# A change to a kernel

A Trainium2 kernel in raw Bass. Each change is traced through the code before it is run; then its result is given, and at the end why.

## The kernel

This version passes the check below. Parts that the changes do not touch are left out, as marked.

~~~python
from contextlib import ExitStack
import numpy as np
import concourse.bass as bass
from concourse import mybir
ALU = mybir.AluOpType
ACT = mybir.ActivationFunctionType
F32 = mybir.dt.float32
F16 = mybir.dt.float16
BF16 = mybir.dt.bfloat16
I32 = mybir.dt.int32
U32 = mybir.dt.uint32
AX_X = mybir.AxisListType.X
P = 128
B, L, D = 16, 512, 128
NT = L // P
H, HD = 16, 8
G = H // 4
MROW = 4 * HD
HP = H // 2
NR0, TOPK, ED = 16, 4, 64
NC = 1 + NR0 * ED // P
KVW = 2 * D + 1 + NR0
E1, F1 = 8, 512
FC = F1 // P
CAP = B * L + P
NTILE = B * NT + E1
RING = 4
SL = 5
U = 6
NTAB = NTILE + U
EPS = 1e-5
EPS_Z = 1e-4
BIG = 256.0
# ... lines 34 to 41 stand in the diff
    t = np.zeros((P, int(KO[-1])), f)
    def put(k, v):
        t[:, KO[k]:KO[k + 1]] = v
    i = np.arange(P)
    put(K_ID, np.eye(P))
    row = i[:, None] % 64 + 64 * np.arange(2)[None, :]
    upper = np.where(i[None, None, :] > row[:, :, None], -1e10, 0.0)
    lower = np.where(i[None, None, :] < row[:, :, None], -1e10, 0.0)
    put(K_NEG, np.stack([upper, lower], 1).reshape(P, 4 * P))
    put(K_EYE, i[:, None] % 64 == np.arange(64)[None, :])
    put(K_BD, (i[:, None] // HD == i[None, :] // HD))
    put(K_BH, (i[:, None] // HD == np.arange(H)[None, :]))
    put(K_T, i[:, None] + P * np.arange(NT)[None, :])
    put(K_TRI, (i[:, None] < i[None, :]))
    put(K_ONE, 1.0)
    idx = (f(np.pi / 2) * np.arange(1, L + 1, dtype=f) / f(L)).astype(f)
    put(K_SINB, np.sin(idx).astype(f)[None, :])
    put(K_COSB, np.cos(idx).astype(f)[None, :])
    sc = np.stack([np.sin(idx).reshape(NT, P).T, np.cos(idx).reshape(NT, P).T], 1).astype(f)
    put(K_SC, sc.reshape(P, 2 * NT))
    inv = (f(1.0) / np.power(f(10000.0), np.arange(0, HD, 2, dtype=f) / f(HD))).astype(f)
    ang = (np.arange(L, dtype=f)[None, :] * inv[(i % HD) // 2][:, None]).astype(f)
    put(K_RC, np.cos(ang))
    put(K_RS, np.sin(ang) * np.where(i % 2 == 0, -1.0, 1.0)[:, None])
    put(K_E, np.concatenate([np.arange(E1) * CAP, E1 - np.arange(E1), np.arange(E1 + 1)])[None, :].astype(f))
    put(K_J, np.arange(NTAB)[None, :])
    return t
# ... lines 69 to 72 left out
SLOTS = [[(0, 0, 0, 0), (1, 1, 0, 0)], [(0, 2, 0, 0), (1, 3, 0, 0)],
# ... lines 74 to 77 left out
NS = SL * G
VALUES = {1: (0, 1), 3: (2, 3), 4: (4,)}
# ... lines 80 to 86 left out
FIRST = placed(
    stats0=[-57.35],
    norm0=[-49.85],
    xnT0=[-47.65],
    kvr=[-46, -45.65, -45.5, -44.4],
    up=[-43, -40.85, -39.8, -38.8, -38.75, -36.4, -36.15, -35.2, -35],
    q=[-41.75],
    kv=[-41.6],
    route0=[-43.7],
    gate=[-41.3],
    attn0=[-40.4],
    gT=[-40.05],
    at0T=[-39.05])
SECOND = placed(
    down=[-34.9, -33.5, -33.2, -30.9, -30.85, -30.2, -29.3, -28.65, -27.8],
    gated=[-36.55, -35, -34.1, -33.5, -33.05, -32.45, -29.9, -28.6],
    x1=[-27.4],
    stats1=[-26.25],
    norm1=[-25.65],
    xnT1=[-25.1],
    rope=[-24.3, -23.3],
    parts=[-23.55, -22.35],
# ... lines 109 to 114 left out
    sort=[-18.25, -17.5, -14.95, -13.45])
ATTENTION = placed(
    score=[0, 0.1, 1.45, 3.05, 7.4, 8.2, 9.25, 10.3, 12.35, 13.05, 13.85, 14.05, 14.6, 14.7, 15.2, 15.35, 15.75,
# ... lines 118 to 122 left out
    value=[1.45, 7.5, 9.7, 12.65, 13.95, 14.35, 14.95, 15.65, 17, 19.2, 20.15, 20.2],
    sums=[14.4, 20.45],
    heads=[14.85, 21.25],
    mT=[22.85],
# ... lines 127 to 132 stand in the diff
def tile(n):
    return TILE0 + STEP * n
LAST += [(tile(n) + 0.05, "load", n + U) for n in range(NTILE - U)]
LAST += [(tile(n - 1) - 0.5, "staged", n) for n in range(NTILE)] + [(tile(n - 1) + 0.3, "rows", n) for n in range(NTILE)]
LAST += [(tile(n - 1) - 0.15, "turned", n) for n in range(NTILE)] + [(tile(n), "hidden", n) for n in range(NTILE)]
# ... lines 138 to 144 stand in the diff
FREED = {
    "xnT0": ("xnT0", 1), "kvr": ("kvr", NT), "up": ("up", NC), "q": ("q", 1), "kv": ("kv", 1), "attn0": ("at0", 1),
    "gT": ("gT", 1), "at0T": ("at0T", 1), "x1": ("x1", 1), "xnT1": ("xl", 1), "logits": ("logits", 1),
    "rope": ("rope", 2), "v": ("vst", 1), "heads": ("heads", 2), "ranks": ("base", 1), "mrows": ("mrow", G), "mT": ("mT", 1), "out": ("x2", 1),
}
TWO = ("attn0", "rope")
def banks(order):
# ... lines 152 to 154 left out
        at = turns.pop(0)
# ... lines 156 to 160 left out
    for stage in order:
        name, b, i = stage
        if name in ("max", "score"):
            work[stage] = [(snext, free[snext])]
            free[snext] = ("max", b * G * NU + i + 1) if name == "max" else ("exp", b * NS + i + 1)
# ... lines 166 to 198 left out
SEMS = once(
    "xnT0_mm kvr_mm up_mm q_mm kv_mm attn0_mm gT_mm at0T_mm downs y_mm xnT1_mm logits_mm qk_mm v_mm ranks_mm "
    "m_mm max_mm score_mm pv oT_mm mT_mm out_mm xsT_mm h_mm yo_mm "
# ... lines 202 to 209 stand in the diff
def place(nc, ctx, io):
    m = Memory()
    def sb(name, shape, dt=F32, where=ctx):
        return where.enter_context(nc.sbuf_tensor(name, shape, dt))
    m.X = sb("X", [P, B * NT, D])
    m.kc = sb("kc", [P, int(KO[-1])])
    m.base = sb("base", [P, E1])
    m.token = sb("token", [P, NT])
    m.zeros = sb("zeros", [P, D + 2])
    m.qp = [sb(f"qp{i}", [P, HP, L], F16) for i in range(2)]
    m.kp = [sb(f"kp{i}", [P, HP, L], F16) for i in range(2)]
    flow = sb("flow", [P, 2 * NT * H * VW + RING * 2 * L])
    m.vst = [flow[:, i * NT * H * VW:(i + 1) * NT * H * VW].rearrange("p (t h c) -> p t h c", t=NT, h=H) for i in range(2)]
    m.pt = flow[:, 2 * NT * H * VW:].rearrange("p (r c) -> p r c", r=RING)
    m.wo1 = sb("wo1", [P, D])
    m.eyeb = sb("eyeb", [P, P // 2], BF16)
    m.identh = sb("identh", [P, P], F16)
    m.negb = sb("negb", [P, 2, 2, P], BF16)
    m.nm = sb("nm", [P, 2, NT, 4])
    m.mt = sb("mt", [P, 2, NT, P], F16)
# ... lines 230 to 234 left out
    early = sb("early", [P, NC * L + (NC - 1) * L])
    m.hid = early[:, 0:NC * L].rearrange("p (c l) -> p c l", c=NC)
    m.share = early[:, NC * L:]
# ... lines 238 to 240 left out
    m.qs = m.share[:, NT * KVW + 2 * L:NT * KVW + 4 * L].rearrange("p (s l) -> p s l", s=2)
    m.gates = m.share.rearrange("p (c l) -> p c l", c=NC - 1)
    with ExitStack() as side:
        m.wq = sb("wq", [P, D], where=side)
        m.wkv = sb("wkv", [P, KVW], where=side)
        m.bkv = sb("bkv", [P, KVW], where=side)
        m.wo = sb("wo", [P, D], where=side)
        m.up = sb("up", [P, NC * P], where=side)
        m.down = sb("down", [P, NC, D], where=side)
        m.cols = sb("cols", [P, 2], where=side)
        m.qk16 = sb("qk16", [P, 4 * D], F16, side)
        m.v16 = sb("v16", [P, D], F16, side)
        m.o16 = sb("o16", [P, D], F16, side)
        m.rw1 = sb("rw1", [P, E1], where=side)
        m.rb1 = sb("rb1", [P, E1], where=side)
        m.trib = sb("trib", [P, P], BF16, side)
        m.oneb = sb("oneb", [P, P], BF16, side)
        m.neghalf = sb("neghalf", [P, NT], where=side)
# ... lines 259 to 269 left out
        m.parts = sb("parts", [P, 2, L], F16, side)
        m.at0 = sb("at0", [P, NT, H, HD], where=side)
        m.at0T = sb("at0T", [P, L], where=side)
        m.sm = sb("sm", [P, 3, NT], where=side)
        m.e0 = sb("e0", [P, NT, NR0], where=side)
        m.px = sb("px", [P, NT, NR0 + NSENT], where=side)
# ... lines 276 to 279 left out
        m.gT = m.yT[0:NR0, :]
# ... lines 281 to 296 left out
    m.jr = sb("jr", [P, 4, NTAB])
    m.ji = sb("ji", [P, 3, NTAB], I32)
# ... lines 299 to 302 left out
    both = m.w1s[:, :, :].rearrange("p w f -> p (w f)")[:, 0:2 * (E1 + 1) * NTAB].rearrange("p (k e j) -> p k e j", k=2, j=NTAB)
# ... lines 304 to 308 left out
    m.relay = [nc.dram_tensor("relay_" + n, [H, k, HD, L], F16, kind="Internal").ap() for n, k in (("q", 2), ("k", 3))]
    m.gate_d = nc.dram_tensor("gate_rows", [NR0, L], F32, kind="Internal").ap()
    m.xs_d = nc.dram_tensor("xs", [(E1 + 1) * CAP, D + 2], F32, kind="Internal").ap()
    m.x2_d = nc.dram_tensor("x2", [B * L, D], F32, kind="Internal").ap()
    m.x_d = io["x"].rearrange("b (t p) d -> p b t d", p=P)
    m.x2_b = m.x2_d.rearrange("(b t p) d -> p b t d", t=NT, p=P)
    m.out_d = io["out"].rearrange("b (t p) d -> p b t d", p=P)
    m.out_r = io["out"].rearrange("b l d -> (b l) d")
    m.PV = 4
    return m
# ... lines 319 to 325 stand in the diff
    pe = nc.tensor
    ident = const(m, K_ID)
    def bank(stage, n=0):
# ... lines 329 to 331 left out
        return m.PS[:, i, :]
    def turn(ps, src, done):
        for t in range(NT):
# ... lines 335 to 340 stand in the diff
        if t == 0:
            pe.wait_ge(s["xnT0"], b + 1)
        ps = bank(("kvr", b, t))
        pe.matmul(ps[:, 0:KVW], m.xnT[0][:, t * P:(t + 1) * P], m.wkv[:, :], start=True, stop=True).then_inc(s["kvr_mm"], 1)
# ... lines 345 to 354 stand in the diff
        pe.wait_ge(s["ks"], NT * (b + 1))
        ps = bank(("kv", b, i))
        for sc in range(2):
# ... lines 358 to 361 left out
    def attn0(b, i):
        pe.wait_ge(s["kv"], b + 1)
        pe.wait_ge(s["qs"], b + 1)
        got = [bank(("attn0", b, i), n) for n in range(2)]
        for t in range(NT):
            for sc in range(2):
                ins = pe.matmul(got[t // 2][:, t % 2 * 256:t % 2 * 256 + D + H], m.qs[:, sc, t * P:(t + 1) * P],
                                m.kvm[:, sc, :], start=(sc == 0), stop=(sc == 1))
        ins.then_inc(s["attn0_mm"], 1)
    def gT(b, i):
        pe.wait_ge(s["gate"], b + 1)
        ps = bank(("gT", b, i))
        for t in range(NT):
            ins = pe.transpose(ps[0:NR0, t * P:(t + 1) * P], m.gate[:, t, :], ident)
        ins.then_inc(s["gT_mm"], 1)
    def at0T(b, i):
        pe.wait_ge(s["at0"], b + 1)
# ... lines 379 to 384 stand in the diff
        else:
            pe.wait_ge(s["gated"], b * (NC - 1) + c)
        pe.matmul(m.acc, m.down[:, c, :], m.hid[:, c, :], start=(c == 0), stop=False)
        if c == NC - 1:
            pe.matmul(m.acc, m.wo[:, :], m.at0T[:, :], start=False, stop=True).then_inc(s["downs"], 1)
# ... lines 390 to 392 left out
    def xnT1(b, i):
        pe.wait_ge(s["norm1"], b + 1)
        turn(bank(("xnT1", b, i)), lambda t: m.xn[1][:, t, 0:D], "xnT1_mm")
    def logits(b, i):
        pe.wait_ge(s["xh"], b + 1)
        ps = bank(("logits", b, i))
        for t in range(NT):
            ins = pe.matmul(ps[:, t * E1:(t + 1) * E1], m.xnT[1][:, t * P:(t + 1) * P], m.rw1[:, :], start=True, stop=True)
        ins.then_inc(s["logits_mm"], 1)
    def rope(b, n):
        pe.wait_ge(s["xl"], b + 1)
        for sw in range(2):
            ps = bank(("rope", b, n), sw)
            w = m.qk16[:, (2 * n + sw) * D:(2 * n + sw + 1) * D]
            pe.matmul(ps, w, m.xh, start=True, stop=False)
            pe.matmul(ps, w, m.xl, start=False, stop=True).then_inc(s["qk_mm"], 1)
    def v(b, i):
        ps = bank(("v", b, i))
        for t in range(NT):
            o = ps[:, t * P:(t + 1) * P]
            pe.matmul(o, m.xh[:, t * P:(t + 1) * P], m.v16[:, :], start=True, stop=False)
# ... lines 414 to 419 stand in the diff
            o = ps[:, t * E1:(t + 1) * E1]
            for r in range(t):
                ins = pe.matmul(o, m.oneb[:, :], m.ohb[:, r, :], start=(r == 0), stop=(t == NT and r == NT - 1))
            if t < NT:
                ins = pe.matmul(o, m.trib[:, :], m.ohb[:, t, :], start=(t == 0), stop=True)
# ... lines 425 to 430 left out
    def head(tensor, b, h, columns):
        at = 64 * (h % 2)
        return tensor[b % 2][at:at + MROW + 2, h // 2, columns]
    def masks(ps, places, side, done):
        for half in range(2):
            for k in range(2):
                first, last = places[k][0] // P, places[k][-1] // P
                o = ps[:, k, :].rearrange("p (a c) -> p a c", c=P)[:, first:last + 1:max(last - first, 1), 64 * half:64 * half + 64]
                rows = slice(64 * k, 64 * k + 64)
                ins = pe.matmul(o, m.negb[rows, side, half, :],
                                m.eyeb[rows, :].unsqueeze(1).to_broadcast([64, len(places[k]), 64]),
                                start=False, stop=(half == 1), skip_group_check=True)
        ins.then_inc(s[done], 1)
# ... lines 444 to 449 stand in the diff
            w = (qt + 1) * P
            pe.matmul(ps[:, k, o:o + w], head(m.qp, b, 4 * g + h, slice(qt * P, (qt + 1) * P)),
                      head(m.kp, b, 4 * g + h, slice(0, w)), start=(o == 0), stop=False, skip_group_check=True)
        masks(ps, [[o + qt * P for bank, _, qt, o in MAXIMA[n] if bank == k] for k in range(2)], 1, "max_mm")
    def mrows(b, g):
        pe.wait_ge(s["mparts"], b * G + g + 1)
        ps = bank(("mrows", b, g)).bitcast(F16)
        for t in range(NT):
            ins = pe.transpose(ps[:, t * P:(t + 1) * P], m.mt[:, g % 2, t, :], m.identh[:, :])
        ins.then_inc(s["m_mm"], 1)
    def scores(b, u):
# ... lines 461 to 463 left out
        ps = score_banks(("score", b, u))
        for k, j, kt, o in sorted(SLOTS[u % SL], key=lambda part: part[3]):
            h = 4 * g + j
            ins = pe.matmul(ps[:, k, o:o + L - kt * P], head(m.kp, b, h, slice(kt * P, (kt + 1) * P)),
                            head(m.qp, b, h, slice(kt * P, L)), start=(o == 0), stop=True, skip_group_check=True)
        ins.then_inc(s["score_mm"], 1)
    def value(b, u):
        g = u // SL
        pe.wait_ge(s["kept"], b * NS + u + 1)
        if u == 1:
            pe.wait_ge(s["vst"], b + 1)
        half = b * 2 + g // 2
        if u % (2 * SL) == 1 and half:
            pe.wait_ge(s["oT"], half)
        parts = [(n, *part) for n in VALUES[u % SL] for part in SLOTS[n]]
# ... lines 479 to 500 left out
    def hidden(_, n):
# ... lines 502 to 504 left out
        at = work[("hidden", 0, n)][0][0]
# ... lines 506 to 509 left out
    def outputs(_, n):
        if n == 0:
            pe.wait_ge(s["d_w2"], 16)
# ... lines 513 to 515 left out
        for c in range(FC):
            ins = pe.matmul(ps[:, 0:D], m.act1[:, n % 2, c * P:(c + 1) * P], m.w2[:, bass.ds(off + c * D, D)],
                            start=(c == 0), stop=(c == FC - 1))
        ins.then_inc(s["yo_mm"], 1)
# ... lines 520 to 527 stand in the diff
def scalar_program(nc, m, s, order, work):
    act = nc.scalar
    def wk(stage, n=0):
        return m.PS[:, work[stage][n][0], :]
    def xnT0(b, i):
        act.wait_ge(s["xnT0_mm"], b + 1)
        act.copy(m.xnT[0][:, :], wk(("xnT0", b, i))).then_inc(s["xnT0"], 1)
    def up(b, c):
        act.wait_ge(s["up_mm"], b * NC + c + 1)
        if c == 0 and b:
            act.wait_ge(s["downs"], b)
        act.activation(m.hid[:, c, :], wk(("up", b, c)), ACT.Gelu).then_inc(s["up"], 1)
    def q(b, i):
        act.wait_ge(s["q_mm"], b + 1)
        if b:
            act.wait_ge(s["qs"], b)
        act.activation(m.qT[:, :], wk(("q", b, i)), ACT.Relu, bias=m.cols[:, 0:1]).then_inc(s["q"], 1)
    def route0(b, i):
        act.wait_ge(s["sub0"], b + 1)
        act.activation(m.e0[:, :, :], m.e0[:, :, :], ACT.Exp).then_inc(s["e0"], 1)
    def gT(b, i):
# ... lines 549 to 551 left out
        act.copy(m.gT, wk(("gT", b, i))[0:NR0, :]).then_inc(s["gT"], 1)
    def at0T(b, i):
        act.wait_ge(s["at0T_mm"], b + 1)
        act.copy(m.at0T[:, :], wk(("at0T", b, i))).then_inc(s["at0T"], 1)
    def down(b, c):
        if c == NC - 1:
            act.wait_ge(s["downs"], b + 1)
            act.wait_ge(s["d_gate"], 16 * (b + 1))
            act.activation(m.yT[:, :], wk(("down", b, 0)), ACT.Identity, bias=m.cols[:, 1:2]).then_inc(s["yT"], 1)
    def xnT1(b, i):
        act.wait_ge(s["xnT1_mm"], b + 1)
        ps = wk(("xnT1", b, i))
        act.copy(m.xh, ps)
        act.copy(m.xnT[1][:, :], ps).then_inc(s["xh"], 1)
    def parts(b, n):
        act.wait_ge(s["rotated"], 2 * b + n + 1)
        if b:
            act.wait_ge(s["d_relay" + "qk"[n]], 16 * (2 + n) * b)
# ... lines 570 to 576 stand in the diff
            to = m.vst[b % 2][:, :, :, 16 * half:16 * half + HD].rearrange("p t (g j) d -> p t g j d", j=4)
            ins = act.copy(to[:, :, half::2, :, :], src.rearrange("p t g (j d) -> p t g j d", d=HD))
        ins.then_inc(s["vst"], 1)
    def route1(b, i):
        act.wait_ge(s["sub1"], b + 1)
        act.activation(m.e1[:, :, :], m.e1[:, :, :], ACT.Exp).then_inc(s["e1"], 1)
    def mrows(b, g):
        act.wait_ge(s["m_mm"], b * G + g + 1)
        ps = wk(("mrows", b, g)).bitcast(F16)
        for k in range(2):
            for x in range(2):
                at = 64 * k + 32 * x
                ins = act.copy(m.qp[b % 2][64 * k + MROW:64 * k + MROW + 2, 2 * g + x, :], ps[at:at + 2, 0:L])
        ins.then_inc(s["mrow"], 1)
    def scores(b, u):
        n = b * NS + u
# ... lines 593 to 595 left out
        i = work[("score", b, u)][0][0]
        act.activation(m.pt[:, n % RING, :], m.PS[:, i:i + 2, :].rearrange("p k c -> p (k c)"), ACT.Exp,
                       scale=1.0 / SCALE).then_inc(s["exp"], 1)
    def sums(b, i):
# ... lines 600 to 602 left out
        act.copy(m.oT[:, :], m.PS[:, m.PV, :]).then_inc(s["oT"], 1)
    def mT(b, i):
        act.wait_ge(s["mT_mm"], b + 1)
        act.copy(m.mT[:, :], wk(("mT", b, i))).then_inc(s["mT"], 1)
    def staged(_, n):
        if n == 0:
            act.wait_ge(s["tables"], 1)
            act.wait_ge(s["d_w1"], 16)
# ... lines 611 to 613 left out
        act.copy(m.w1s[:, n % WS, :], m.w1[:, bass.ds(off, 2 * F1)]).then_inc(s["staged"], 1)
    def turned(_, n):
        act.wait_ge(s["xsT_mm"], n + 1)
        if n >= 2:
            act.wait_ge(s["h_mm"], n - 1)
        act.copy(m.xsT[:, n % 2, :], wk(("turned", 0, n))[:, 0:P]).then_inc(s["xsT"], 1)
    def hidden(_, n):
        act.wait_ge(s["h_mm"], n + 1)
# ... lines 622 to 638 stand in the diff
def vector_program(nc, m, s, order, work):
    dve = nc.vector
    chain = [0]
    def wk(stage, n=0):
# ... lines 643 to 645 left out
    def then(ins):
        chain[0] += 1
        ins.then_inc(s["chain"], 1)
        dve.wait_ge(s["chain"], chain[0])
    def stats(n, b):
        xt = m.X[:, b * NT:(b + 1) * NT, :]
# ... lines 652 to 659 left out
    def normalize(n, b):
        xt = m.X[:, b * NT:(b + 1) * NT, :]
        dve.wait_ge(s[f"rstd{n}"], b + 1)
        for t in range(NT):
            ins = dve.tensor_scalar(m.xn[n][:, t, 0:D], xt[:, t, :], m.mv[:, n, t, 0:1], m.rstd[:, n, t:t + 1],
# ... lines 665 to 671 stand in the diff
        if b:
            dve.wait_ge(s["xnT0_mm"], b)
        normalize(0, b)
    def norm1(b, i):
        if b:
            dve.wait_ge(s["xnT1_mm"], b)
            dve.wait_ge(s["d_sorted"], 16 * NT * b)
        normalize(1, b)
    def kvr(b, t):
        dve.wait_ge(s["kvr_mm"], b * NT + t + 1)
        if t == 0 and b:
            dve.wait_ge(s["gated"], (NC - 1) * b)
        dve.tensor_tensor(m.kvr[:, t, :], wk(("kvr", b, t))[:, 0:KVW], m.bkv[:, :], ALU.add).then_inc(s["kvr"], 1)
        dve.wait_ge(s["kvr"], b * NT + t + 1)
        for sc in range(2):
            ins = dve.tensor_scalar(m.ks[:, t, sc, :], m.kvr[:, t, 0:D], 0.0,
                                    const(m, K_SC)[:, sc * NT + t:sc * NT + t + 1], ALU.max, ALU.mult)
        ins.then_inc(s["ks"], 1)
    def kv(b, i):
# ... lines 691 to 694 left out
        for sc in range(2):
            dve.tensor_tensor(m.kvm[:, sc, 0:D], ps[:, sc * 256:sc * 256 + D], const(m, K_BD), ALU.mult)
            ins = dve.tensor_scalar(m.kvm[:, sc, D:], const(m, K_BH), ps[:, sc * 256 + D:sc * 256 + D + 1], None, ALU.mult)
        ins.then_inc(s["kv"], 1)
    def shifted(src, width, ex, done):
        then(dve.tensor_reduce(m.sm[:, 0, :], src, AX_X, ALU.max))
        dve.tensor_tensor(ex, src, m.sm[:, 0, :].unsqueeze(2).to_broadcast([P, NT, width]),
                          ALU.subtract).then_inc(s[done], 1)
    def shares(ex, width, out):
        then(dve.tensor_reduce(m.sm[:, 1, :], ex, AX_X, ALU.add))
        then(dve.reciprocal(m.sm[:, 2, :], m.sm[:, 1, :]))
        return dve.tensor_tensor(out, ex, m.sm[:, 2, :].unsqueeze(2).to_broadcast([P, NT, width]), ALU.mult)
    def route0(b, i):
        dve.wait_ge(s["kvr"], NT * (b + 1))
# ... lines 709 to 714 stand in the diff
            ins = dve.max(m.top[:, t, :], m.px[:, t, 0:NR0])
        then(ins)
        then(dve.memset(m.top[:, :, TOPK:], -1.0))
        alone()
        for t in range(NT):
            ins = dve.match_replace(m.rest[:, t, :], m.top[:, t, :], m.px[:, t, :], 0.0)
# ... lines 721 to 723 left out
        dve.tensor_tensor(m.gate[:, :, :], m.px[:, :, 0:NR0], m.rest[:, :, 0:NR0], ALU.subtract).then_inc(s["gate"], 1)
    def attn0(b, i):
        got = [wk(("attn0", b, i), n) for n in range(2)]
        dve.wait_ge(s["attn0_mm"], b + 1)
        for n in range(2):
            o = got[n].rearrange("p (t c) -> p t c", t=2)
            ins = dve.tensor_scalar(m.den[:, 2 * n:2 * n + 2, :], o[:, :, D:D + H], EPS_Z, None, ALU.max)
# ... lines 731 to 734 left out
        for n in range(2):
            o = got[n].rearrange("p (t c) -> p t c", t=2)[:, :, 0:D].rearrange("p t (h d) -> p t h d", h=H)
# ... lines 737 to 739 left out
    def x1(b, i):
        xt = m.X[:, b * NT:(b + 1) * NT, :]
        dve.wait_ge(s["y_mm"], b + 1)
        dve.tensor_tensor(xt, xt, wk(("x1", b, i)).rearrange("p (t d) -> p t d", t=NT), ALU.add).then_inc(s["x1"], 1)
    def stats1(b, i):
        dve.wait_ge(s["x1"], b + 1)
        stats(1, b)
    def xnT1(b, i):
        dve.wait_ge(s["xh"], b + 1)
        dve.tensor_tensor(m.xl, wk(("xnT1", b, i)), m.xh, ALU.subtract).then_inc(s["xl"], 1)
    def logits(b, i):
        dve.wait_ge(s["logits_mm"], b + 1)
        dve.tensor_tensor(m.lg1[:, :, :], wk(("logits", b, i))[:, 0:NT * E1].rearrange("p (t e) -> p t e", t=NT),
                          m.rb1[:, :].unsqueeze(1).to_broadcast([P, NT, E1]), ALU.add).then_inc(s["logits"], 1)
    def rope(b, n):
# ... lines 755 to 757 left out
        dve.tensor_tensor(m.ra[:, :], wk(("rope", b, n), 0), const(m, K_RC), ALU.mult)
        dve.wait_ge(s["qk_mm"], 2 * (2 * b + n) + 2)
        dve.tensor_tensor(m.rb[:, :], wk(("rope", b, n), 1), const(m, K_RS), ALU.mult).then_inc(s["rope"], 1)
    def parts(b, n):
        dve.wait_ge(s["high"], 2 * b + n + 1)
        if b:
# ... lines 764 to 769 stand in the diff
        dve.wait_ge(s["e1"], b + 1)
        if b:
            dve.wait_ge(s["d_sorted"], 16 * NT * b)
# ... lines 773 to 775 left out
        desc = m.kc[:, int(KO[K_E]) + E1:int(KO[K_E]) + 2 * E1].unsqueeze(1).to_broadcast([P, NT, E1])
        then(dve.tensor_tensor(m.rk[:, :, :], m.p1[:, :, :], m.s1[:, 3, :].unsqueeze(2).to_broadcast([P, NT, E1]),
# ... lines 778 to 782 left out
        first = m.s1[:, 4, :].unsqueeze(2).to_broadcast([P, NT, E1])
        dve.tensor_tensor(m.ohb[:, :, :], first, desc, ALU.is_equal)
        dve.tensor_tensor(m.oh[:, :, :], first, desc, ALU.is_equal).then_inc(s["onehot"], 1)
    def ranks(b, i):
# ... lines 787 to 791 left out
        dve.tensor_tensor(m.base[:, :], m.base[:, :], ps[:, NT * E1:(NT + 1) * E1], ALU.add).then_inc(s["base"], 1)
        then(dve.tensor_tensor(m.rk[:, :, :], m.rk[:, :, :], m.oh[:, :, :], ALU.mult))
        dve.tensor_scalar(m.token[:, :], m.token[:, :], float(L), None, ALU.add)
        then(dve.tensor_reduce(m.s1[:, 2, :], m.rk[:, :, :], AX_X, ALU.add))
        if b:
            dve.wait_ge(s["d_sorted"], 16 * NT * b)
        dve.tensor_copy(m.xn[1][:, :, D], m.token[:, :])
        dve.tensor_copy(m.slotu[:, :], m.s1[:, 2, :]).then_inc(s["slots"], 1)
    def maxima(b, i):
        g, n = divmod(i, NU)
# ... lines 802 to 807 left out
        elif n < 4:
# ... lines 809 to 812 left out
            dve.tensor_reduce(nm[:, 1, :].rearrange("p (c k) -> p k c", k=2),
                              ps.rearrange("p k (c q) -> p k c q", c=2), AX_X, ALU.max,
                              negate=True).then_inc(s["max"], 1)
# ... lines 816 to 822 stand in the diff
        dve.tensor_scalar(mt[:, :, :, :, 0], nm, 1.0 / BIG, None, ALU.mult)
        then(dve.tensor_scalar(m.nms[:, :, :, :], nm, 1.0 / BIG, None, ALU.mult))
        dve.tensor_tensor(mt[:, :, :, :, 1], m.nms[:, :, :, :], mt[:, :, :, :, 0],
                          ALU.subtract).then_inc(s["mparts"], 1)
    def heads(b, i):
# ... lines 828 to 831 left out
        then(dve.reciprocal(m.rsum[:, :, :], o[:, :, :, HD]))
        if i == 0 and b:
            dve.wait_ge(s["mT_mm"], b)
        r = m.rsum[:, :, :].unsqueeze(3).to_broadcast([P, NT, 8, HD])
        dve.tensor_tensor(m.merged[:, :, i, :, :], o[:, :, :, 0:HD], r, ALU.mult).then_inc(s["heads"], 1)
    def out(b, i):
        xt = m.X[:, b * NT:(b + 1) * NT, :]
        ps = wk(("out", b, i)).rearrange("p (t d) -> p t d", t=NT)
        dve.wait_ge(s["out_mm"], b + 1)
        if b < B - LATE:
            dve.tensor_tensor(xt, xt, ps, ALU.add).then_inc(s["x2"], 1)
        else:
            dve.wait_ge(s["d_x1"], 16 * (b - (B - LATE) + 1))
            dve.tensor_copy(xt, ps).then_inc(s["x2"], 1)
    def tables(_, k):
# ... lines 847 to 852 left out
        if k == 0:
            dve.wait_ge(s["vst"], B)
            dve.wait_ge(s["d_sorted"], 16 * NT * B)
            dve.tensor_copy(ti[:, 0, 0:E1], m.base[:, :]).then_inc(s["rowzero"], 1)
# ... lines 857 to 887 left out
    def hidden(_, n):
        at = work[("hidden", 0, n)][0][0]
# ... lines 890 to 892 left out
        dve.scalar_tensor_tensor(out=m.tanh[:, n % 2, :], in0=m.tanh[:, n % 2, :], scalar=1.0, in1=m.PS[:, at, :],
                                 op0=ALU.add, op1=ALU.mult).then_inc(s["silu"], 1)
# ... lines 895 to 897 left out
    def rows(_, n):
# ... lines 899 to 902 left out
        dve.tensor_copy(m.rowu[:, u:u + 1], m.xsb[:, u, D:D + 1]).then_inc(s["rows"], 1)
    def outputs(_, n):
# ... lines 905 to 909 left out
        dve.scalar_tensor_tensor(out=m.ysb[:, u, :], in0=wk(("outputs", 0, n))[:, 0:D], scalar=m.xsb[:, u, D + 1:D + 2],
                                 in1=m.x2g[:, u, :], op0=ALU.mult, op1=ALU.add).then_inc(s["ycopy"], 1)
    share = dict(stats0=stats0, norm0=norm0, norm1=norm1, kvr=kvr, kv=kv, route0=route0, gate=gate, attn0=attn0, x1=x1,
# ... lines 913 to 929 stand in the diff
        pool.sem_inc(s["junk"], 1)
    def stats(n, b):
        pool.wait_ge(s[f"mean{n}"], b + 1)
        pool.tensor_scalar(m.ve[:, n, :], m.mv[:, n, :, 1], EPS, None, ALU.add).then_inc(s[f"var{n}"], 1)
        pool.wait_ge(s[f"var{n}"], b + 1)
        pool.tensor_tensor(m.rstd[:, n, :], m.ve[:, n, :], m.neghalf[:, :], ALU.pow).then_inc(s[f"rstd{n}"], 1)
    def stats0(b, i):
        stats(0, b)
    def stats1(b, i):
# ... lines 939 to 949 stand in the diff
        n = b * NS + u
        pool.wait_ge(s["exp"], n + 1)
        at = [o for bank, _, _, o in SLOTS[u % SL] if bank == 0]
# ... lines 953 to 957 left out
        for part in diagonal:
            ins = pool.affine_select(part, part, [[0, part.shape[1]], [1, P]], ALU.is_ge, nothing, base=0, channel_multiplier=-1)
        ins.then_inc(s["kept"], 1)
    def rope(b, n):
        pool.wait_ge(s["rope"], 2 * b + n + 1)
        pool.tensor_tensor(m.ra[:, :], m.ra[:, :], m.rb[:, :], ALU.add).then_inc(s["rotated"], 1)
    def sort(b, t):
# ... lines 965 to 967 left out
        pool.indirect_dma_start(m.xs_d, bass.IndirectOffsetOnAxis(ap=m.slotu[:, t:t + 1], axis=0),
                                m.xn[1][:, t, :], None).then_inc(s["d_sorted"], 16)
    def spares(_, i):
        pool.wait_ge(s["v_mm"], B)
        pool.wait_ge(s["ranks_mm"], B)
        pool.wait_ge(s["d_relayk"], 48 * B)
        pool.memset(m.x2g[:, :, :], 0.0).then_inc(s["spare"], 1)
    def rows(_, n):
        u = n % U
        if n == 0:
            pool.wait_ge(s["spare"], 1)
            pool.wait_ge(s["d_x2"], 16 * (B - LATE))
            pool.wait_ge(s["d_x1"], 16 * LATE)
        if n >= U:
            pool.wait_ge(s["ycopy"], n - U + 1)
        pool.wait_ge(s["rows"], n + 1)
        alone()
        pool.indirect_dma_start(m.x2g[:, u, :], None, m.x2_d, bass.IndirectOffsetOnAxis(ap=m.rowu[:, u:u + 1], axis=0),
                                bounds_check=B * L - 1, oob_is_err=False).then_inc(s[f"d_xg{u}"], 16)
    def outputs(_, n):
        u = n % U
        pool.wait_ge(s["ycopy"], n + 1)
        pool.wait_ge(s["rows"], n + 1)
# ... lines 991 to 1020 stand in the diff
    pool.wait_ge(s["x2"], B)
    for u in range(U):
        pool.wait_ge(s[f"d_ys{u}"], 16 * (NTILE // U))
    for b in range(B - LATE, B):
        pool.dma_start(m.out_d[:, b], m.X[:, b * NT:(b + 1) * NT, :], accum_op=ALU.add).then_inc(s["d_out"], 16)
    pool.wait_ge(s["d_out"], 16 * LATE)
def sync_program(nc, m, s, io, order):
    sp = nc.sync
# ... lines 1029 to 1042 stand in the diff
            sp.wait_ge(s["d_relayed"], 16 * 10 * b)
        for c, src in enumerate((m.qkh, m.qkl, m.qkh)[:2 + n]):
            sp.dma_start(m.relay[n][:, c, :, :], src[:, n, :]).then_inc(s["d_relay" + "qk"[n]], 16)
    def relayed(b, i):
# ... lines 1047 to 1053 stand in the diff
            rows = m.qp[b % 2][at:at + 2, :, :].rearrange("r h l -> r (h l)").rearrange("r (a c) -> r a c", c=2 * D)
            sp.dma_start(rows, nothing).then_inc(s["d_relayed"], 16)
        for n in range(2):
            sp.wait_ge(s["d_relay" + "qk"[n]], 16 * (2 + n) * (b + 1))
            for half in range(2):
                for k in range(2):
                    first = half if n else 0
                    src = m.relay[n][k::2, first:first + 2, :, :].rearrange("h c d l -> (c d) h l")
                    at = 64 * k + 2 * HD * half
                    sp.dma_start((m.qp, m.kp)[n][b % 2][at:at + 2 * HD, :, :], src).then_inc(s["d_relayed"], 16)
    def w1(_, i):
        sp.wait_ge(s["downs"], B)
        sp.wait_ge(s["gated"], (NC - 1) * B)
        sp.dma_start(m.w1, io["w1"]).then_inc(s["d_w1"], 16)
    def w2(_, i):
        sp.wait_ge(s["v_mm"], B)
        sp.wait_ge(s["vst"], B)
        sp.wait_ge(s["ranks_mm"], B)
        sp.wait_ge(s["slots"], B)
        sp.wait_ge(s["d_sorted"], 16 * NT * B)
        sp.dma_start(m.w2[:, :], io["w2"]).then_inc(s["d_w2"], 16)
    def pads(_, i):
        sp.wait_ge(s["rowzero"], 1)
        for e in range(E1):
            row = sp.value_load(m.ti[0:1, 0, e:e + 1], min_val=0, max_val=E1 * CAP - P)
            sp.dma_start(m.xs_d[bass.ds(row, P), :], m.zeros[:, :]).then_inc(s["d_pad"], 16)
        sp.dma_start(m.xs_d[E1 * CAP:E1 * CAP + P, :], m.zeros[:, :]).then_inc(s["d_pad"], 16)
    def load(_, n):
        u = n % U
        if n == 0:
            sp.wait_ge(s["d_pad"], 16 * (E1 + 1))
            sp.wait_ge(s["tables"], 1)
        if n >= U:
            sp.wait_ge(s["xsT_mm"], n - U + 1)
            sp.wait_ge(s["rows"], n - U + 1)
# ... lines 1089 to 1091 left out
    def keep(b, late):
        src = m.X[:, b * NT:(b + 1) * NT, :]
        if late:
            sp.wait_ge(s["x2"], b + 1)
        else:
# ... lines 1097 to 1109 stand in the diff
def program(nc, io):
    order = stages()
    work = banks(order)
    with ExitStack() as ctx:
        s = {n: ctx.enter_context(nc.semaphore("s_" + n)) for n in SEMS + ["junk"]}
        m = place(nc, ctx, io)
        sync_program(nc, m, s, io, order)
        pool_program(nc, m, s, order, work)
        vector_program(nc, m, s, order, work)
        scalar_program(nc, m, s, order, work)
        tensor_program(nc, m, s, order, work)
_INS = [("x", (B, L, D), "float32"), ("consts", (P, int(KO[-1])), "float32"), ("wkv", (P, KVW), "float32"),
# ... lines 1122 to 1127 stand in the diff
    io = {n: nc.dram_tensor("in_" + n, list(s), mybir.dt.from_np(np.dtype(d)), kind="ExternalInput").ap()
          for n, s, d in _INS}
    io["out"] = nc.dram_tensor("out_y", [B, L, D], F32, kind="ExternalOutput").ap()
    program(nc, io)
def layouts(a):
    f = np.float32
    swap = np.arange(D) ^ 1
    t = lambda w: np.ascontiguousarray(w.T)
    up = np.concatenate([a["L0_ffn_shared_up"].reshape(-1, D), a["L0_ffn_routed_up"].reshape(-1, D)])
    dn = np.concatenate([a["L0_ffn_shared_down"], a["L0_ffn_routed_down"]])
    dn = dn.transpose(0, 2, 1).reshape(NC, P, D).transpose(1, 0, 2)
# ... lines 1139 to 1145 stand in the diff
        "cols": np.stack([a["L0_attn_bq"], a["L0_attn_bo"]], 1), "up": t(up), "down": dn,
        "qk16": np.concatenate([a["L1_attn_qw"], a["L1_attn_qw"][:, swap], a["L1_attn_kw"], a["L1_attn_kw"][:, swap]], 1),
        "v16": a["L1_attn_vw"], "o16": by_place(a["L1_attn_ow"]), "rw1": a["L1_ffn_router_w"], "rb1": rows(a["L1_ffn_router_b"]),
# ... lines 1149 to 1151 left out
def kernel(**inputs):
# ... lines 1153 to 1156 left out
    arrays = {"in_" + n: np.ascontiguousarray(v) for n, v in layouts({n: np.asarray(v) for n, v in inputs.items()}).items()}
    r = _run(nc, [arrays], core_ids=[0])
    return r.results[0]["out_y"]
~~~

## The check

Each version is built for the chip and then run in the instruction-level simulator with its race detector on. The run must end, and the outputs must be finite and agree with the reference within bounds. A version can fail by a data race, a semaphore race, a deadlock, NaN or inf, wrong values, a read of memory that it has not written, or a refusal by the build. The simulator fills memory that was never written with NaN and refuses most reads of bytes that still belong to an earlier tile.

## Change 1, to the kernel above

~~~diff
--- before.py
+++ after.py
@@ -34,8 +34,8 @@
 NSENT = 4
 VW = 32
 SCALE = float(np.sqrt(np.float16(D)))
-K_ID, K_NEG, K_BD, K_TRI, K_ONE, K_SINB, K_COSB, K_RC, K_RS, K_SC, K_BH, K_T, K_E, K_J, K_EYE = range(15)
-WIDTHS = [P, 4 * P, P, P, P, L, L, L, L, 2 * NT, H, NT, 3 * E1 + 1, NTAB, P // 2]
+K_ID, K_SC, K_BD, K_BH, K_SINB, K_COSB, K_NEG, K_EYE, K_TRI, K_ONE, K_RC, K_RS, K_T, K_E, K_J = range(15)
+WIDTHS = [P, 2 * NT, P, H, L, L, 4 * P, P // 2, P, P, L, L, NT, 3 * E1 + 1, NTAB]
 KO = np.concatenate([[0], np.cumsum(WIDTHS)]).astype(int)
 def constants():
     f = np.float32
@@ -127,6 +127,8 @@
     out=[24.55])
 KEEP = [(max(at for at, name, _ in SECOND if name == "x1") + 0.5, "keep", 0),
         (max(at for at, name, _ in ATTENTION if name == "out") + 0.5, "keep", 1)]
+OPENING = [FIRST + SECOND + ATTENTION, FIRST + SECOND + ATTENTION]
+START = [(-60, "early", 0), (-46, "fill", 0), (-45.9, "fill", 1), (-42.9, "casts", 0)]
 LAST = [(-19.5, "w1", 0), (-4.5, "w2", 0), (-13, "spares", 0)] + [(-12.4 + 1.2 * k, "tables", k) for k in range(6)]
 LAST += [(-11, "pads", 0)] + [(-5, "load", n) for n in range(U)]
 TILE0, STEP = 0, 1.3
@@ -138,7 +140,9 @@
 LAST += [(tile(n + 1) + 0.15, "outputs", n) for n in range(NTILE)]
 NBETWEEN = sum(tile(n) < max(at for at, *_ in ATTENTION) + 2 * STEP for n in range(NTILE))
 def stages():
-    out = [(NS * b + at, name, b, i) for b in range(B) for at, name, i in FIRST + SECOND + ATTENTION + KEEP]
+    out = [(NS * b + at, name, b, i) for b in range(B)
+           for at, name, i in (OPENING[b] if b < len(OPENING) else FIRST + SECOND + ATTENTION) + KEEP]
+    out += [(at, name, 0, i) for at, name, i in START]
     out += [(NS * (B - 1) + at, name, 0, i) for at, name, i in LAST]
     out = [stage for stage in out if stage[1] != "keep" or (stage[2] >= B - LATE) == (stage[3] == 0)]
     return [tuple(stage) for _, *stage in sorted(out, key=lambda stage: stage[0])]
@@ -202,8 +206,8 @@
     "casts xnT0 up q gT at0T e0 yT xh high vst e1 mrow exp oT mT xsT staged tanh ycopy "
     "mean0 mean1 norm0 norm1 kvr ks kv px gate at0 x1 xl logits rope low onehot base slots mparts sub0 sub1 "
     "max heads x2 tables rowzero silu glu chain "
-    "fills kept ones var0 var1 rstd0 rstd1 qs gated rotated noaT spare rows zero "
-    "d_x d_w d_restx d_gate d_gates d_relayq d_relayk d_relayed d_sorted d_w1 d_w2 d_pad d_x1 d_x2 d_out"
+    "fills kept var0 var1 rstd0 rstd1 qs gated rotated noaT spare rows zero "
+    "d_x d_nextx d_big d_w d_wup d_wq d_wrest d_restx d_gate d_gates0 d_gates1 d_relayq d_relayk d_relayed d_sorted d_w1 d_w2 d_pad d_x1 d_x2 d_out"
 ) + [f"d_{kind}{u}" for kind in ("xs", "xg", "ys") for u in range(U)]
 class Memory:
     pass
@@ -319,7 +323,7 @@
 def const(m, i):
     return m.kc[:, int(KO[i]):int(KO[i + 1])]
 WS = 3
-NW = 13
+NW, NWUP, NWREST = 3, 3, 9
 LATE = 2
 NOROW = 2 * B * L
 def tensor_program(nc, m, s, order, work):
@@ -335,6 +339,8 @@
             ins = pe.transpose(ps[:, t * P:(t + 1) * P], src(t), ident)
         ins.then_inc(s[done], 1)
     def xnT0(b, i):
+        if b == 0:
+            pe.wait_ge(s["d_w"], 16 * NW)
         pe.wait_ge(s["norm0"], b + 1)
         turn(bank(("xnT0", b, i)), lambda t: m.xn[0][:, t, :], "xnT0_mm")
     def kvr(b, t):
@@ -345,10 +351,14 @@
     def up(b, c):
         if c == 0:
             pe.wait_ge(s["xnT0"], b + 1)
+            if b == 0:
+                pe.wait_ge(s["d_wup"], 16 * NWUP)
         ps = bank(("up", b, c))
         pe.matmul(ps, m.up[:, c * P:(c + 1) * P], m.xnT[0][:, :], start=True, stop=True).then_inc(s["up_mm"], 1)
     def q(b, i):
         pe.wait_ge(s["xnT0"], b + 1)
+        if b == 0:
+            pe.wait_ge(s["d_wup"], 16 * NWUP)
         ps = bank(("q", b, i))
         pe.matmul(ps, m.wq[:, :], m.xnT[0][:, :], start=True, stop=True).then_inc(s["q_mm"], 1)
     def kv(b, i):
@@ -379,6 +389,8 @@
         turn(bank(("at0T", b, i)), lambda t: m.at0[:, t, :, :].rearrange("p h d -> p (h d)"), "at0T_mm")
     def down(b, c):
         if c == 0:
+            if b == 0:
+                pe.wait_ge(s["d_wrest"], 16 * NWREST)
             pe.wait_ge(s["at0T"], b + 1)
             pe.wait_ge(s["up"], b * NC + 1)
             m.acc = bank(("down", b, c))
@@ -414,6 +426,8 @@
             ins = pe.matmul(o, m.xl[:, t * P:(t + 1) * P], m.v16[:, :], start=False, stop=True)
         ins.then_inc(s["v_mm"], 1)
     def ranks(b, i):
+        if b == 0:
+            pe.wait_ge(s["casts"], 1)
         pe.wait_ge(s["onehot"], b + 1)
         ps = bank(("ranks", b, i))
         for t in range(NT + 1):
@@ -444,6 +458,10 @@
     def maxima(b, i):
         g, n = divmod(i, NU)
         if i == 0:
+            if b == 0:
+                pe.wait_ge(s["casts"], 1)
+            if b == 0:
+                pe.wait_ge(s["d_big"], 16 * 4)
             pe.wait_ge(s["d_relayed"], 16 * 10 * (b + 1))
         ps = score_banks(("max", b, i))
         for k, h, qt, o in sorted(MAXIMA[n], key=lambda part: part[3]):
@@ -520,8 +538,6 @@
     share = dict(xnT0=xnT0, kvr=kvr, up=up, q=q, kv=kv, attn0=attn0, gT=gT, at0T=at0T, down=down, x1=x1, xnT1=xnT1,
                  logits=logits, rope=rope, v=v, ranks=ranks, max=maxima, mrows=mrows, score=scores, value=value,
                  heads=heads, mT=mT, out=out, turned=turned, hidden=hidden, outputs=outputs)
-    pe.wait_ge(s["d_w"], 16 * NW)
-    pe.wait_ge(s["casts"], 1)
     for name, b, i in order:
         if name in share:
             share[name](b, i)
@@ -570,7 +586,9 @@
         act.copy(m.qkh[:, n, :], m.ra[:, :]).then_inc(s["high"], 1)
     def v(b, i):
         act.wait_ge(s["v_mm"], b + 1)
-        if b >= 2:
+        if b < 2:
+            act.wait_ge(s["fills"], 4)
+        else:
             act.wait_ge(s["pv"], 3 * G * (b - 1))
         for half in range(2):
             src = wk(("v", b, i)).rearrange("p (t h d) -> p t h d", d=32, t=NT)[:, :, half::2, :]
@@ -622,17 +640,17 @@
         if n >= 2:
             act.wait_ge(s["silu"], n - 1)
         act.activation(m.tanh[:, n % 2, :], wk(("hidden", 0, n)), ACT.Tanh, scale=0.5).then_inc(s["tanh"], 1)
-    share = dict(xnT0=xnT0, up=up, q=q, route0=route0, gT=gT, at0T=at0T, down=down, xnT1=xnT1, parts=parts,
+    def casts(_, i):
+        act.wait_ge(s["d_wrest"], 16 * NWREST)
+        act.copy(m.eyeb[:, :], const(m, K_EYE))
+        act.copy(m.identh[:, :], const(m, K_ID))
+        act.copy(m.negb[:, :, :, :], const(m, K_NEG).rearrange("p (s h c) -> p s h c", s=2, h=2))
+        act.copy(m.trib[:, :], const(m, K_TRI))
+        act.copy(m.oneb[:, :], const(m, K_ONE))
+        act.copy(m.wo1[:, :], m.o16[:, :]).then_inc(s["casts"], 1)
+    share = dict(casts=casts, xnT0=xnT0, up=up, q=q, route0=route0, gT=gT, at0T=at0T, down=down, xnT1=xnT1, parts=parts,
                  v=v, route1=route1, mrows=mrows, score=scores, sums=sums, mT=mT, staged=staged, turned=turned,
                  hidden=hidden)
-    act.wait_ge(s["d_w"], 16 * NW)
-    act.copy(m.eyeb[:, :], const(m, K_EYE))
-    act.copy(m.identh[:, :], const(m, K_ID))
-    act.copy(m.negb[:, :, :, :], const(m, K_NEG).rearrange("p (s h c) -> p s h c", s=2, h=2))
-    act.copy(m.trib[:, :], const(m, K_TRI))
-    act.copy(m.oneb[:, :], const(m, K_ONE))
-    act.copy(m.wo1[:, :], m.o16[:, :]).then_inc(s["casts"], 1)
-    act.wait_ge(s["fills"], 3)
     for name, b, i in order:
         if name in share:
             share[name](b, i)
@@ -665,7 +683,11 @@
                                     ALU.subtract, ALU.mult)
         ins.then_inc(s[f"norm{n}"], 1)
     def stats0(b, i):
+        if b == 0:
+            dve.wait_ge(s["d_x"], 16)
         if b == 1:
+            dve.wait_ge(s["d_nextx"], 16)
+        if b == 2:
             dve.wait_ge(s["d_restx"], 16)
         stats(0, b)
     def norm0(b, i):
@@ -709,6 +731,8 @@
         shifted(m.kvr[:, :, 2 * D + 1:], NR0, m.e0[:, :, :], "sub0")
     def gate(b, i):
         dve.wait_ge(s["e0"], b + 1)
+        if b == 0:
+            dve.wait_ge(s["fills"], 1)
         then(shares(m.e0[:, :, :], NR0, m.px[:, :, 0:NR0]))
         alone()
         for t in range(NT):
@@ -764,6 +788,10 @@
             dve.wait_ge(s["d_relay" + "qk"[n]], 16 * (2 + n) * b)
         dve.tensor_tensor(m.qkl[:, n, :], m.ra[:, :], m.qkh[:, n, :], ALU.subtract).then_inc(s["low"], 1)
     def route1(b, i):
+        if b == 0:
+            dve.wait_ge(s["d_wrest"], 16 * NWREST)
+            dve.tensor_scalar(m.token[:, :], const(m, K_T), -float(L), None, ALU.add)
+            then(dve.tensor_copy(m.base[:, :], m.kc[:, int(KO[K_E]):int(KO[K_E]) + E1]))
         dve.wait_ge(s["logits"], b + 1)
         shifted(m.lg1[:, :, :], E1, m.e1[:, :, :], "sub1")
     def expert(b, i):
@@ -816,7 +844,9 @@
     def mparts(b, g):
         n = b * G + g
         dve.wait_ge(s["max"], (n + 1) * NU)
-        if n >= 2:
+        if n < 2:
+            dve.wait_ge(s["fills"], 2)
+        else:
             dve.wait_ge(s["m_mm"], n - 1)
         mt = m.mt[:, g % 2, :, :].rearrange("p t (k x r) -> p t k x r", k=2, x=2)
         nm = m.nm[:, g % 2, :, :].rearrange("p t (x k) -> p t k x", k=2)
@@ -913,17 +943,9 @@
                  stats1=stats1, xnT1=xnT1, logits=logits, rope=rope, parts=parts, route1=route1, expert=expert,
                  ranks=ranks, max=maxima, mparts=mparts, heads=heads, out=out, tables=tables, hidden=hidden,
                  rows=rows, outputs=outputs)
-    dve.wait_ge(s["d_x"], 16)
-    dve.wait_ge(s["fills"], 3)
-    started = False
     for name, b, i in order:
         if name in share:
             share[name](b, i)
-            if not started:
-                started = True
-                dve.wait_ge(s["d_w"], 16 * NW)
-                dve.tensor_scalar(m.token[:, :], const(m, K_T), -float(L), None, ALU.add)
-                then(dve.tensor_copy(m.base[:, :], m.kc[:, int(KO[K_E]):int(KO[K_E]) + E1]))
 def pool_program(nc, m, s, order, work):
     pool = nc.gpsimd
     def alone():
@@ -939,11 +961,12 @@
         stats(1, b)
     def q(b, i):
         pool.wait_ge(s["q"], b + 1)
+        if b == 0:
+            pool.wait_ge(s["d_wq"], 16)
         pool.tensor_tensor(m.qs[:, 0, :], m.qT[:, :], const(m, K_SINB), ALU.mult)
         pool.tensor_tensor(m.qs[:, 1, :], m.qT[:, :], const(m, K_COSB), ALU.mult).then_inc(s["qs"], 1)
     def gated(b, c):
-        if c == 1:
-            pool.wait_ge(s["d_gates"], 32 * (b + 1))
+        pool.wait_ge(s[f"d_gates{(c - 1) // (NC // 2)}"], 32 * (b + 1))
         pool.wait_ge(s["up"], b * NC + c + 1)
         pool.tensor_tensor(m.hid[:, c, :], m.hid[:, c, :], m.gates[:, c - 1, :], ALU.mult).then_inc(s["gated"], 1)
     def scores(b, u):
@@ -991,30 +1014,28 @@
         alone()
         pool.indirect_dma_start(m.out_r, bass.IndirectOffsetOnAxis(ap=m.rowu[:, u:u + 1], axis=0), m.ysb[:, u, :], None,
                                 bounds_check=B * L - 1, oob_is_err=False).then_inc(s[f"d_ys{u}"], 16)
-    share = dict(stats0=stats0, stats1=stats1, q=q, gated=gated, score=scores, rope=rope, sort=sort, spares=spares, rows=rows,
+    def early(_, i):
+        pool.memset(m.neghalf[:, :], -0.5)
+    def fill(_, k):
+        if k == 0:
+            pool.memset(m.px[:, :, NR0:], -1.0)
+            pool.memset(m.zeros[:, :], 0.0).then_inc(s["fills"], 1)
+            pool.wait_ge(s["fills"], 1)
+            pool.memset(m.zeros[:, D:D + 1], float(NOROW))
+            pool.memset(m.mt[:, :, :, :], 0.0).then_inc(s["fills"], 1)
+        elif k == 1:
+            pool.memset(m.vst[0][:, :, :, :], 0.0)
+            pool.memset(m.vst[1][:, :, :, :], 0.0).then_inc(s["fills"], 1)
+            pool.wait_ge(s["fills"], 3)
+            for i in range(2):
+                for half in range(2):
+                    ones = m.vst[i][:, :, :, 16 * half + HD:16 * half + HD + 1].rearrange("p t (g j) d -> p t g j d", j=4)
+                    for t in range(NT):
+                        ins = pool.memset(ones[:, t, half::2, :, :], 1.0)
+            ins.then_inc(s["fills"], 1)
+    share = dict(early=early, fill=fill, stats0=stats0, stats1=stats1, q=q, gated=gated, score=scores, rope=rope, sort=sort, spares=spares, rows=rows,
                  outputs=outputs)
     nothing = pool.to_reg(0.0)
-    pool.memset(m.neghalf[:, :], -0.5)
-    pool.memset(m.zeros[:, :], 0.0).then_inc(s["zero"], 1)
-    pool.wait_ge(s["zero"], 1)
-    pool.memset(m.zeros[:, D:D + 1], float(NOROW))
-    pool.memset(m.px[:, :, NR0:], -1.0)
-    pool.memset(m.mt[:, :, :, :], 0.0)
-    for i in range(2):
-        pool.memset(m.vst[i][:, :, :, :], 0.0).then_inc(s["fills"], 1)
-    pool.wait_ge(s["fills"], 2)
-    for i in range(2):
-        for half in range(2):
-            ones = m.vst[i][:, :, :, 16 * half + HD:16 * half + HD + 1].rearrange("p t (g j) d -> p t g j d", j=4)
-            for t in range(NT):
-                ins = pool.memset(ones[:, t, half::2, :, :], 1.0)
-    ins.then_inc(s["fills"], 1)
-    pool.wait_ge(s["fills"], 3)
-    for i in range(2):
-        for k in range(2):
-            pool.memset(m.kp[i][64 * k + MROW:64 * k + MROW + 2, :, :], BIG).then_inc(s["ones"], 1)
-            pool.wait_ge(s["ones"], 2 * i + k + 1)
-    pool.wait_ge(s["d_w"], 16 * NW)
     for name, b, i in order:
         if name in share:
             share[name](b, i)
@@ -1029,14 +1050,16 @@
     def gT(b, i):
         sp.wait_ge(s["gT"], b + 1)
         if b:
-            sp.wait_ge(s["d_gates"], 32 * b)
+            sp.wait_ge(s["d_gates0"], 32 * b)
+            sp.wait_ge(s["d_gates1"], 32 * b)
         sp.dma_start(m.gate_d, m.gT).then_inc(s["d_gate"], 16)
         sp.wait_ge(s["d_gate"], 16 * (b + 1))
         sp.wait_ge(s["attn0_mm"], b + 1)
         sp.wait_ge(s["gate"], b + 1)
-        for i in range(2):
-            src = m.gate_d.rearrange("(c i) l -> i c l", i=2)[i].unsqueeze(0).to_broadcast([ED, NC - 1, L])
-            sp.dma_start(m.gates[i * ED:(i + 1) * ED, :, :], src).then_inc(s["d_gates"], 16)
+        for c in range(0, NC - 1, NC // 2):
+            for i in range(2):
+                src = m.gate_d.rearrange("(c i) l -> i c l", i=2)[i, c:c + NC // 2].unsqueeze(0).to_broadcast([ED, NC // 2, L])
+                sp.dma_start(m.gates[i * ED:(i + 1) * ED, c:c + NC // 2, :], src).then_inc(s[f"d_gates{c // (NC // 2)}"], 16)
     def parts(b, n):
         sp.wait_ge(s["low"], 2 * b + n + 1)
         if b:
@@ -1047,7 +1070,7 @@
         if b >= 2:
             sp.wait_ge(s["score_mm"], NS * (b - 1))
         else:
-            sp.wait_ge(s["fills"], 1)
+            sp.wait_ge(s["fills"], 2)
         nothing = m.zeros[0:2, 0:D].bitcast(F16).unsqueeze(1).to_broadcast([2, HP * L // (2 * D), 2 * D])
         for k in range(2):
             at = 64 * k + MROW
@@ -1097,13 +1120,27 @@
             sp.wait_ge(s["x1"], b + 1)
         sp.dma_start(m.x2_b[:, b], src).then_inc(s["d_x2" if late else "d_x1"], 16)
     share = dict(gT=gT, parts=parts, relay=relayed, keep=keep, w1=w1, w2=w2, pads=pads, load=load)
+    def consts(first, last, done):
+        a, z = int(KO[first]), int(KO[last + 1])
+        sp.dma_start(m.kc[:, a:z], io["consts"][:, a:z]).then_inc(s[done], 16)
     sp.dma_start(m.X[:, 0:NT, :], m.x_d[:, 0]).then_inc(s["d_x"], 16)
-    for to, name in ((m.kc, "consts"), (m.wkv, "wkv"), (m.bkv, "bkv"), (m.wq, "wq"), (m.wo, "wo"), (m.cols, "cols"),
-                     (m.up, "up"), (m.qk16, "qk16"), (m.v16, "v16"), (m.o16, "o16"), (m.rw1, "rw1"), (m.rb1, "rb1")):
+    consts(K_ID, K_BH, "d_w")
+    for to, name in ((m.wkv, "wkv"), (m.bkv, "bkv")):
         sp.dma_start(to[:, :], io[name]).then_inc(s["d_w"], 16)
-    sp.dma_start(m.down[:, :, :], io["down"]).then_inc(s["d_w"], 16)
-    sp.dma_start(m.X[:, NT:, :], m.x_d[:, 1:].rearrange("p b t d -> p (b t) d")).then_inc(s["d_restx"], 16)
-    sp.wait_ge(s["ones"], 4)
+    for to, name in ((m.wq, "wq"), (m.cols, "cols"), (m.up, "up")):
+        sp.dma_start(to[:, :], io[name]).then_inc(s["d_wup"], 16)
+    consts(K_SINB, K_COSB, "d_wq")
+    sp.dma_start(m.X[:, NT:2 * NT, :], m.x_d[:, 1]).then_inc(s["d_nextx"], 16)
+    sp.dma_start(m.down[:, :, :], io["down"]).then_inc(s["d_wrest"], 16)
+    for to, name in ((m.wo, "wo"), (m.qk16, "qk16"), (m.rw1, "rw1"), (m.rb1, "rb1"), (m.v16, "v16"), (m.o16, "o16")):
+        sp.dma_start(to[:, :], io[name]).then_inc(s["d_wrest"], 16)
+    consts(K_NEG, K_ONE, "d_wrest")
+    consts(K_RC, K_J, "d_wrest")
+    for i in range(2):
+        for half in range(2):
+            at = 64 * half + MROW
+            sp.dma_start(m.kp[i][at:at + 2, :, :].rearrange("r h l -> r (h l)"), io["big"]).then_inc(s["d_big"], 16)
+    sp.dma_start(m.X[:, 2 * NT:, :], m.x_d[:, 2:].rearrange("p b t d -> p (b t) d")).then_inc(s["d_restx"], 16)
     for name, b, i in order:
         if name in share:
             share[name](b, i)
@@ -1122,6 +1159,7 @@
         ("bkv", (P, KVW), "float32"), ("wq", (P, D), "float32"), ("wo", (P, D), "float32"),
         ("cols", (P, 2), "float32"), ("up", (P, NC * P), "float32"), ("down", (P, NC, D), "float32"),
         ("qk16", (P, 4 * D), "float16"), ("v16", (P, D), "float16"), ("o16", (P, D), "float16"),
+        ("big", (2, HP * L), "float16"),
         ("rw1", (P, E1), "float32"), ("rb1", (P, E1), "float32"),
         ("w1", (P, E1 * 2 * F1), "float32"), ("w2", (P, E1 * FC * D), "float32")]
 def build(nc):
@@ -1139,7 +1177,7 @@
     rows = lambda v: np.broadcast_to(v[None, :], (P, v.size))
     by_place = lambda w: w.reshape(2, 2, 4, HD, D).transpose(0, 2, 1, 3, 4).reshape(D, D)
     return {
-        "x": a["L0_attn_x"], "consts": constants(),
+        "x": a["L0_attn_x"], "consts": constants(), "big": np.full((2, HP * L), BIG, np.float16),
         "wkv": np.concatenate([a["L0_attn_Wk"].T, a["L0_attn_Wv"].T, np.zeros((D, 1), f), a["L0_ffn_router_w"].T], 1),
         "bkv": rows(np.concatenate([a["L0_attn_bk"], a["L0_attn_bv"], np.ones(1, f), np.zeros(NR0, f)])),
         "wq": t(a["L0_attn_Wq"]), "wo": t(a["L0_attn_Wo"]),
~~~

### Trace

1. The diff, hunk by hunk, without judgement.
   - `K_*` and `WIDTHS`: reordered columns of `m.kc`.
   - `OPENING`, `START`, `stages()`: new stages `early`, `fill` 0 and 1, `casts`.
   - `SEMS`: drops `ones`, `d_gates`; adds `d_nextx d_big d_wup d_wq d_wrest d_gates0 d_gates1`.
   - `NW, NWUP, NWREST = 3, 3, 9`.
   - PE: one opening wait is split over `xnT0`, `up`, `q`, `down`, `ranks`, `maxima`.
   - ACT: casts become a stage; `v` waits on `fills`.
   - DVE: opening waits move to `stats0`, `gate`, `route1`, `mparts`; `token` and `base` are set in `route1`.
   - Pool: memsets become `early` and `fill`; `q` waits `d_wq`; `gated` waits one of two semaphores; the `kp` memsets go.
   - SP: gates load in halves; `relayed` waits `fills` 2; loads are regrouped; `kp` rows come from `io["big"]`.
   - `_INS` and `layouts`: `big`, (2, HP*L) fp16.

2. Column layout. The old widths are 128, 512, 128, 128, 128, four of 512, 8, 16, 4, 25, NTAB, 64. The new list pairs ID 128, SC 8, BD 128, BH 16, SINB and COSB 512, NEG 512, EYE 64, TRI and ONE 128, RC and RS 512, T 4, E 25, J NTAB. It is the same multiset, so `kc` has the same size, and `put` goes by name. The loads cover `K_ID..K_BH`, `K_SINB..K_COSB`, `K_NEG..K_ONE`, `K_RC..K_J`: all fifteen, disjoint.

3. DMA counts. `d_w`: one consts load, `wkv`, `bkv` = 3, so 48 matches `16 * NW`. `d_wup`: `wq`, `cols`, `up` = 3. `d_wrest`: `down`, then six in the loop, then two consts = 9, so 144. `d_wq` 16, `d_big` 2×2 = 4 DMAs = 64. Each wait asks for the whole total; the Trainium skill's DMA page says only the full increment means the data landed, and no partial sum is used here.

4. Does every reader of a weight still have a wait? PE: `xnT0` at b=0 waits `d_w`, covering `ident` and, later in PE order (-47.65 before -46), `wkv`. `up` and `q` wait `d_wup`. `down` c=0 waits `d_wrest`, at -34.9, ahead of `xnT1` (-25.1) and `rope` (-24.3), so `wo`, `qk16`, `rw1`, `v16` follow. Batch 1 stages come 20 later: `up` of b=1 at -23 trails its b=0 stage, so no b=1 stage overtakes its guard.

5. Other engines. DVE `kvr` reads `bkv` and `K_SC` after `kvr_mm`, which PE raised after `d_w`; `kv` reads `K_BD`, `K_BH` later on DVE. ACT `q` reads `cols` after `q_mm`, behind `d_wup`. Pool `q` reads SINB and COSB after `d_wq`. DVE `logits` (`rb1`) follows `logits_mm`, and `rope` (`K_RC`, `K_RS`) follows `qk_mm`, both behind PE's `d_wrest`. `route1` waits `d_wrest` itself before `K_T` and `K_E`, which serves `expert` too.

6. `token` and `base`: could anything use them before `route1` of b=0? The printed users are `ranks` and `tables`; `ranks` waits for `onehot` work that `expert` makes from `route1`'s exponentials. Here `then(...)` waits for the `base` copy, issued after the `token` write on a FIFO engine. Ordered.

7. Casts. Stage `casts` at -42.9 on ACT waits 144 and raises `casts` after `wo1`, its last copy. `trib` and `oneb` are read in `ranks`, which waits; `negb` and `eyeb` in `maxima`, which waits; `identh` in `mrows`, needing `mparts` and so the maxima. `wo1` is for the late projection. The load needs nothing from ACT, so no cycle arises.

8. Pool fills. Pool order: `early` (-60), `stats0` (-57.35), `fill` 0, `fill` 1, `q`. `neghalf` has no semaphore; is its read in `stats` exposed? The GPSIMD page warns that consecutive Pool instructions are no barrier between cores. However `pool.wait_ge(s[f"var{n}"], b + 1)` waits on a later Pool instruction; its completion needs all eight cores, each of which serves Pool instructions in order, so the memset is done.
   `fill` 0: `px` tail, `zeros` → 1, wait 1, column D, `mt` → 2. `fill` 1: `vst[0]`, `vst[1]` → 3, wait 3, sixteen memsets of ones, the last → 4. One engine raises the counter, in order.

9. Readers of the fills. `gate` b=0 waits 1: `px[:, :, NR0:]` precedes the `zeros` memset. `mparts` n=0 and n=1 wait 2, after both halves of `mt`. ACT `v` b=0 and 1 wait 4 before writing the columns beside the ones, and PE's value matmul waits `vst`, hence inherits it. SP `relayed` waits 2 and reads `zeros[0:2, 0:D]`; `pads` reads column D later on SP, and `mt`'s increment to 2 follows that column's memset.

10. `kp` rows. `at` = 32 and 96, two rows each, `"r h l -> r (h l)"` giving [2, 4096] fp16 against `big` (2, 8×512). Value 256 as before. `relayed` writes rows 0..31 and 64..95, disjoint. First reader `maxima` b=0 i=0 waits 64; scores follow on PE. Shape and dtype agree, with no cast on SP.

11. Gates. NC = 1 + 1024/128 = 9, NC//2 = 4, and `range(0, 8, 4)` gives 0 and 4. The source is [64, 4, 512], the target the same. Each half receives 2×16 = 32. `gated` for c = 1..4 uses `d_gates0`, for 5..8 `d_gates1`, at 32·(b+1). May the second half land over bytes still read as `qs` (columns 2116 to 3139 of `share`)? SP still waits `attn0_mm` and `gate` ahead of both halves. Reuse in the next batch: DVE `kvr` waits `gated` ≥ 8b, the eighth needing `d_gates1`; Pool `q` of b=1 waits for ACT's `q`, which waits for `q_mm`, and PE issues that matmul (-21.75) after `down` c=8 (-27.8), which waits for the eighth `gated`. SP's next `gT` waits both.

12. X. `[0:NT]`, `[NT:2*NT]`, `[2*NT:]` with `x_d[:, 2:]`; `stats0` waits at b = 0, 1, 2, and later batches are behind b=2. The SP prologue now has no waits, so no start-up cycle. Lines of `banks` are omitted; stages such as `pads` that have no bank already pass through it.

13. Weighing. No fault was found. The riskiest new access is the unsemaphored `neghalf` read, closed by the `var` wait; next the second gates half, closed by `s[f"d_gates{(c - 1) // (NC // 2)}"]`. Residual doubt lies in omitted lines that might have relied on the removed opening waits. The forecast is that the version passes.

Verdict before the run: it passes the check (chance of passing: 87 in 100).

### Result

The version passed the check.

## Why change 1 passed

A near version read memory that it had not written, or went out of bounds:

~~~text
RuntimeError: Attempt to read data for sbuf tensor neghalf (id: 42) accessed memory that's uninitialized
~~~

From that version to this one (the hunks that bear on the fault; 12 others are left out):

~~~diff
--- before.py
+++ after.py
@@ -129,6 +129,5 @@
         (max(at for at, name, _ in ATTENTION if name == "out") + 0.5, "keep", 1)]
 OPENING = [FIRST + SECOND + ATTENTION, FIRST + SECOND + ATTENTION]
-START = [(-47, "early", 0), (-46.8, "fill", 0), (-46.7, "fill", 1), (-46.6, "fill", 2), (-46.5, "fill", 3), (-46.4, "fill", 4),
-         (-46.3, "fill", 5), (-43, "casts", 0)]
+START = [(-60, "early", 0), (-46, "fill", 0), (-45.9, "fill", 1), (-42.9, "casts", 0)]
 LAST = [(-19.5, "w1", 0), (-4.5, "w2", 0), (-13, "spares", 0)] + [(-12.4 + 1.2 * k, "tables", k) for k in range(6)]
 LAST += [(-11, "pads", 0)] + [(-5, "load", n) for n in range(U)]
~~~

The easiest place to break is the unsemaphored `pool.memset(m.neghalf[:, :], -0.5)`. The change takes it out of the code ahead of Pool's stage loop and makes it the stage `early`, so only its number in `START` decides where Pool issues it. Its first reader is `pool.tensor_tensor(m.rstd[:, n, :], m.ve[:, n, :], m.neghalf[:, :], ALU.pow)` in `stats0` of batch 0, at -57.35. `(-60, "early", 0)` sorts ahead of that.

The near version had `(-47, "early", 0)`. Pool therefore met `stats0` about ten units earlier and read `neghalf` while no instruction had yet written it. The message names that tensor and says uninitialized. The `var0` wait cannot help when the memset comes after the read.

With `early` first, the wait does its other job: the `var0` instruction follows the memset on Pool, and its completion needs all eight cores, which the Trainium skill's GPSIMD page says are otherwise not ordered between consecutive instructions. In the kernel before the change, the memset stood before the loop and the `d_w` wait.

The deciding rule, first write issued before first read, comes from the code's sort and the message.

On a chip. No chip run of this version is shown, and a pass in the simulator leaves that open.

The trace in hindsight. The forecast was right. Step 8 decided it by writing out Pool's order, `early` at -60 before `stats0` at -57.35. Step 1 miscounts: it names one opening wait on PE, where the diff removes two, `pe.wait_ge(s["d_w"], 16 * NW)` and `pe.wait_ge(s["casts"], 1)`; nothing later rests on that count. Step 13 is incomplete where it credits only the `var` wait: that wait cannot order a memset that Pool issues after the read, so the number -60 is the line that closes the risk. The pass settles, for the simulator, the doubt over unprinted lines leaning on the removed opening waits, and the two halves of the gates. Step 12's remark on `banks` rested on left-out lines, and step 6 relied in part on `expert`, whose middle is not printed.

To carry over. When start-up code on one engine's queue becomes a stage sorted by a number, compare that number with the first reader's on the same queue; a completion wait cannot repair a write that is issued after the read.
